# A change to a kernel

A Trainium2 kernel in Tile. Each change is traced through the code before it is run; then its result is given, and at the end why.

## The inputs

From the reference program:

~~~python
kernel_name = 'mk_recurrent_d2_jaxref_r8_4f5700'
~~~

The reference program's inputs, by name, type and shape:

~~~text
L0_attn_x: float32 [16, 256, 128]
L0_attn_Wq: float32 [128, 512]
L0_attn_Wk: float32 [128, 512]
L0_attn_Wv: float32 [128, 128]
L0_attn_Wg: float32 [128, 128]
L0_attn_Wgk1: float32 [128, 16]
L0_attn_Wgk2: float32 [16, 512]
L0_attn_bgk2: float32 [512]
L0_attn_Wo: float32 [128, 128]
L0_attn_gnw: float32 [32]
L0_ffn_Wg: float32 [8, 128]
L0_ffn_W1: float32 [8, 512, 128]
L0_ffn_b1: float32 [8, 512]
L0_ffn_Wo: float32 [128, 256]
L0_ffn_bo: float32 [128]
L1_attn_w_qkv: float32 [128, 384]
L1_attn_w_proj: float32 [128, 128]
L1_ffn_router_w: float32 [16, 128]
L1_ffn_router_bias: float32 [16]
L1_ffn_bank_mag: float32 [16, 128, 256]
L1_ffn_bank_freq: float32 [16, 128, 256]
L1_ffn_bank_phase: float32 [16, 256]
L1_ffn_bank_down: float32 [16, 256, 128]
L1_ffn_norm_w: float32 [128]
~~~

## The kernel

This version passes the check below. Parts that the changes do not touch are left out, as marked.

~~~python
import itertools
import math
from contextlib import ExitStack
import concourse.bass as bass
import concourse.tile as tile
from concourse import mybir
from concourse._compat import with_exitstack
from concourse.masks import make_causal_mask, make_identity, make_upper_triangular
F32 = mybir.dt.float32
I32 = mybir.dt.int32
BF16 = mybir.dt.bfloat16
AF = mybir.ActivationFunctionType
ALU = mybir.AluOpType
AX = mybir.AxisListType
PSUM = bass.MemoryType.PSUM
P = 128
D = 128
SEQ = 256
CH = 64
BT = 512
NTL = BT // P
NSQ = BT // SEQ
GH, DK, DV = 4, 128, 32
LOW = 16
E0, H0 = 8, 256
AH, AD = 16, 8
E1, H1 = 16, 256
CPB = 8
CP0 = 4
NCH1 = E1 * H1 // P
NT32 = 4096 // P
SLT0 = (2 * 4096 + E0 * (P - 1)) // P
SLT = (2 * 4096 + E1 * (P - 1)) // P
DX = D + 2
WROW = 2 * H1 + 2 * D + 2
FILL = 3
RATE = 0.93
NEG = -3.0e38
INV2PI = 1.0 / (2.0 * math.pi)
TWOPI = 6.283185
MAGIC = 12582912.0
LN_EXP = "natural_log_exp_and_others"
TRIG = "silu_and_others"
def bc(ap, shape):
    return ap.to_broadcast(shape)
def ib(ap, n):
    s = list(ap.shape)
    return ap.unsqueeze(len(s)).to_broadcast(s + [n])
# ... lines 49 to 56 left out
):
    nc = tc.nc
    NT = x.shape[0]
    NB = NT // BT
    cst = ctx.enter_context(tc.tile_pool(name="cst", bufs=1, side="left"))
    xv = x.rearrange("(b t p) d -> b p t d", p=P, t=NTL)
    ov = out.rearrange("(b t p) d -> b p t d", p=P, t=NTL)
    xs = [cst.tile([P, NTL, D], F32, tag=f"x{b}", name=f"x{b}") for b in range(NB)]
    xnx = [cst.tile([P, NTL, DX], F32, tag=f"xnx{b}", name=f"xnx{b}") for b in range(NB)]
    xns = [t[:, :, 0:D] for t in xnx]
    xnTs = [cst.tile([P, BT], F32, tag=f"xnT{b}", name=f"xnT{b}") for b in range(NB)]
    s_sbs = [t.rearrange("p (t d) -> p t d", t=NTL) for t in xnTs]
    nc.sync.dma_start(xs[0], xv[0])
    c0 = ctx.enter_context(ExitStack())
    w0p = c0.enter_context(tc.tile_pool(name="wl0", bufs=1, side="right"))
    sb_wq = w0p.tile([P, GH * DK], F32, name="sb_wq")
    sb_wk = w0p.tile([P, GH * DK], F32, name="sb_wk")
    sb_wvg = w0p.tile([P, 2 * D], F32, name="sb_wvg")
    sb_wgk1 = w0p.tile([P, GH * 32], F32, name="sb_wgk1")
    sb_wgk2 = w0p.tile([P, DK], F32, name="sb_wgk2")
    sb_wo = w0p.tile([P, D], F32, name="sb_wo")
    sb_gnw = w0p.tile([P, 1], F32, name="sb_gnw")
    sb_wg0 = w0p.tile([P, E0], F32, name="sb_wg0")
    sb_b1 = w0p.tile([P, E0, 4], F32, name="sb_b1")
    sb_wo0 = w0p.tile([P, H0 // P, D], F32, name="sb_wo0")
    sb_bo = w0p.tile([P, D], F32, name="sb_bo")
# ... lines 83 to 100 left out
    ident = cst.tile([P, P], F32, name="ident")
    make_identity(nc, ident)
    upper = cst.tile([P, P], F32, name="upper")
    make_upper_triangular(nc, upper, val=1.0, diag=True)
    causal = cst.tile([P, P], F32, name="causal")
    make_causal_mask(nc, causal, mask_val=NEG)
    rev = cst.tile([P, 16], F32, name="rev")
    nc.gpsimd.iota(rev, pattern=[[-1, 16]], base=16, channel_multiplier=0, allow_small_or_imprecise_dtypes=True)
    enum = cst.tile([P, 16], F32, name="enum")
    nc.gpsimd.iota(enum, pattern=[[1, 16]], base=0, channel_multiplier=0, allow_small_or_imprecise_dtypes=True)
    hmask = cst.tile([P, 4], F32, name="hmask")
# ... lines 112 to 114 left out
    one16 = cst.tile([P, 1], F32, name="one16")
    nc.vector.tensor_reduce(one16, ident.rearrange("p (s r) -> p r s", s=4)[:, LOW : LOW + 1, :], AX.X, ALU.add)
    eps5 = cst.tile([P, 1], F32, name="eps5")
    nc.gpsimd.memset(eps5, 1e-5)
    eps6 = cst.tile([P, 1], F32, name="eps6")
    nc.gpsimd.memset(eps6, 1e-6)
    rmask = w0p.tile([P, 2 * BT], F32, name="rmask")
    nc.gpsimd.memset(rmask, 1.0)
    nc.gpsimd.memset(rmask[:, 0 : 2 * BT : CH], 0.0)
    blk = w0p.tile([P, P], F32, name="blk")
# ... lines 125 to 127 left out
    ups = cst.tile([P, P], F32, name="ups")
    make_upper_triangular(nc, ups, val=1.0, diag=False)
    ones = cst.tile([P, P], F32, name="ones")
    nc.gpsimd.memset(ones, 1.0)
    tileno = cst.tile([P, 2 * NT32], F32, name="tileno")
    nc.gpsimd.iota(tileno, pattern=[[1, 2 * NT32]], base=0, channel_multiplier=0, allow_small_or_imprecise_dtypes=True)
    place = cst.tile([P, 1], F32, name="place")
    nc.gpsimd.iota(place, pattern=[[0, 1]], base=0, channel_multiplier=1, allow_small_or_imprecise_dtypes=True)
    places = cst.tile([P, P], F32, name="places")
    nc.gpsimd.iota(places, pattern=[[1, P]], base=0, channel_multiplier=0, allow_small_or_imprecise_dtypes=True)
    iot = cst.tile([P, SLT], F32, name="iot")
    nc.gpsimd.iota(iot, pattern=[[1, SLT]], base=0, channel_multiplier=0, allow_small_or_imprecise_dtypes=True)
    slotno = cst.tile([P, SLT], F32, name="slotno")
# ... lines 141 to 143 left out
    toks = [cst.tile([P, slt], I32, name=f"tok{lay}") for lay, slt in ((0, SLT0), (1, SLT))]
    rows = [cst.tile([P, slt], I32, name=f"row{lay}") for lay, slt in ((0, SLT0), (1, SLT))]
    seconds = [cst.tile([P, slt], F32, name=f"second{lay}") for lay, slt in ((0, SLT0), (1, SLT))]
    dram = ctx.enter_context(tc.tile_pool(name="dram", bufs=1, space=bass.MemoryType.DRAM))
    xnds, yds = [], []
    for lay, slt in ((0, SLT0), (1, SLT)):
        xnds.append(dram.tile([4096, DX], F32, name=f"xnd{lay}"))
        yds.append(dram.tile([2 * 4096 + slt * P, D], F32, name=f"yd{lay}"))
    SYNC = mybir.DependencyInfo(mybir.DependencyClass.Sync, mybir.DependencyReason.DATA)
    NOSYNC = mybir.DependencyInfo(mybir.DependencyClass.NoSync, mybir.DependencyReason.DATA)
    bank = dram.tile([E1, P, WROW], F32, name="bank")
    def bank_copies():
        yield nc.sync.dma_start(bank[:, :, 0:H1], freq)
        yield nc.sync.dma_start(bank[:, :, H1 : 2 * H1], mag)
        for c in range(H1 // P):
            cs = slice(2 * H1 + c * D, 2 * H1 + (c + 1) * D)
            yield nc.sync.dma_start(bank[:, :, cs], down[:, c * P : (c + 1) * P, :])
    sb_ph = cst.tile([P, NCH1], F32, name="sb_ph")
# ... lines 162 to 164 left out
    b1n = dram.tile([P, E0, 4], F32, name="b1n")
    nc.vector.tensor_scalar(sb_b1[:, :, 2:4], sb_b1[:, :, 2:4], -1.0, None, ALU.mult)
    nc.sync.dma_start(b1n, sb_b1)
    def staged(gens, ready=lambda b: True):
        gens, live, b = list(gens), [], 0
        while gens or live:
            if gens and ready(b):
                live.append(gens.pop(0))
                b += 1
            live = [g for g in live if next(g, g) is not g]
            yield
    def normed_T(pool, ps, b, on_act=False):
        xb, xn = xs[b], xns[b]
        mv = pool.tile([P, NTL, 2], F32, tag="mv", name="mv", bufs=3)
        for t in range(NTL):
            st = pool.tile([P, 6], F32, tag="st", name="st", bufs=2)
            nc.vector.bn_stats(st, xb[:, t, :])
            nc.vector.bn_aggr(mv[:, t, :], st)
        rs = pool.tile([P, NTL], F32, tag="rs", name="rs", bufs=3)
        nc.scalar.activation(rs, mv[:, :, 1], AF.Ln, bias=eps5)
        nc.scalar.activation(rs, rs, AF.Exp, scale=-0.5)
        if on_act:
            nb = pool.tile([P, NTL], F32, tag="nb", name="nb", bufs=3)
            nc.vector.scalar_tensor_tensor(nb, mv[:, :, 0], -1.0, rs, ALU.mult, ALU.mult)
        yield
        pt = ps[0].tile([P, NTL, P], F32, tag=ps[1], name="ptn")
# ... lines 191 to 202 left out
    def starts(pool, ne):
        rm = pool.tile([P, ne * NT32], F32, tag="rt_rm", name="rm")
        nc.gpsimd.memset(rm, 1.0)
        nc.gpsimd.memset(rm[:, 0 : ne * NT32 : NT32], 0.0)
        return rm
    def top_one(pool, s, ne, oh, m):
        nc.vector.tensor_reduce(m, s, AX.X, ALU.max)
        cand = pool.tile([P, NT32, ne], F32, tag="rt_c", name="rt_c")
        nc.vector.tensor_tensor(cand, s, ib(m, ne), ALU.is_equal)
        nc.vector.tensor_tensor(
            cand, cand, bc(rev[:, 16 - ne : 16].unsqueeze(1), [P, NT32, ne]), ALU.mult
        )
        cm = pool.tile([P, NT32], F32, tag="rt_m", name="rt_m")
        nc.vector.tensor_reduce(cm, cand, AX.X, ALU.max)
        nc.vector.tensor_tensor(oh, cand, ib(cm, ne), ALU.is_equal)
    def route(pool, ps, sc, ne, slt, lay, emap, rm, ptag, tkw):
        w_ = pool.tile([P, 2, NT32], F32, tag="rt_w", name="rt_w")
        w1_, w2_ = w_[:, 0, :], w_[:, 1, :]
        tv1 = pool.tile([P, NT32], F32, tag="rt_t1", name="rt_t1")
        tv2 = pool.tile([P, NT32], F32, tag="rt_t2", name="rt_t2")
        ohs = [pool.tile([P, NT32, ne], F32, tag=f"rt_oh{c}", name=f"rt_oh{c}") for c in range(2)]
# ... lines 224 to 253 left out
        msk = pool.tile([P, ne, NT32], F32, tag="rt_c", name="msk")
        nc.vector.tensor_tensor(msk.rearrange("p e n -> p n e"), ohs[0], ohs[1], ALU.add)
        cin = pool.tile([P, ne, NT32], F32, tag="rt_cin", name="cin")
# ... lines 257 to 260 left out
        pc = ps.tile([P, ne], F32, tag=ptag, name="pc")
        nc.tensor.matmul(pc, ones, cin[:, :, NT32 - 1], start=True, stop=True)
        cnt = pool.tile([P, ne], F32, tag="rt_cnt", name="rt_cnt")
        nc.vector.tensor_copy(cnt, pc)
        yield
        nt = pool.tile([P, ne], F32, tag="rt_nt", name="rt_nt")
        nc.vector.tensor_scalar(nt, cnt, 63.5, 1.0 / P, ALU.add, ALU.mult)
        nc.vector.tensor_scalar(nt, nt, MAGIC, MAGIC, ALU.add, ALU.subtract)
        inc = pool.tile([P, ne], F32, tag="rt_inc", name="rt_inc")
        nc.vector.tensor_tensor_scan(inc, ones[:, :ne], nt, 0.0, ALU.mult, ALU.add)
        base = pool.tile([P, ne], F32, tag="rt_base", name="rt_base")
# ... lines 272 to 274 left out
        rk = ps.tile([P, ne, NT32], F32, tag=ptag, name="rk")
# ... lines 276 to 278 left out
        slot = pool.tile([P, ne, NT32], F32, tag="rt_cin", name="slot")
        nc.vector.tensor_tensor(slot, rk, ib(base, NT32), ALU.add)
        ds = pool.tile([P, 2, NT32], F32, tag="rt_d", name="ds")
# ... lines 282 to 284 left out
        jt = pool.tile([P, 2, NT32], F32, tag="rt_j", name="jt")
# ... lines 286 to 289 left out
        ge = pool.tile([P, slt, ne], F32, tag="rt_ge", name="rt_ge")
        nc.vector.tensor_tensor(ge, bc(inc.unsqueeze(1), [P, slt, ne]), ib(iot[:, :slt], ne), ALU.is_le)
        em = pool.tile([P, slt], F32, tag="rt_em", name="rt_em")
        nc.vector.tensor_reduce(em, ge, AX.X, ALU.add)
        nc.vector.tensor_scalar(em, em, float(ne - 1), None, ALU.min)
        nc.vector.tensor_copy(emap, em[0:1, :])
        yield
        pT = ps.tile([P, 2, slt], F32, name="pT", **tkw)
        NH = NT32 // 4
        for c in range(2):
            for n0 in range(0, NT32, NH):
                ns = slice(n0, n0 + NH)
                ohp = pool.tile([P, NH, P], BF16, tag="rt_op", name="ohp", bufs=2)
                nc.vector.tensor_tensor(ohp, bc(places.unsqueeze(1), [P, NH, P]), ib(ds[:, c, ns], P), ALU.is_equal)
                ohj = pool.tile([P, NH, 2, slt], BF16, tag="rt_oj", name="ohj", bufs=2)
                hi, lo = ohj[:, :, 0, :], ohj[:, :, 1, :]
                nc.vector.tensor_tensor(hi, bc(iot[:, :slt].unsqueeze(1), [P, NH, slt]), ib(jt[:, c, ns], slt), ALU.is_equal)
                nc.scalar.activation(lo, hi, AF.Copy, scale=place)
                yield
                t0 = c * NT32 + n0
                nc.vector.tensor_tensor(hi, hi, ib(tileno[:, t0 : t0 + NH], slt), ALU.mult)
                for n in range(NH):
                    nc.tensor.matmul(
                        pT, ohp[:, n, :], ohj[:, n].rearrange("p a j -> p (a j)"), start=(t0 + n == 0),
                        stop=(t0 + n == 2 * NT32 - 1),
                    )
                yield
        tb = pool.tile([P, 2, slt], F32, tag="rt_tb", name="tb")
        nc.scalar.copy(tb, pT)
        row, tok = tb[:, 0, :], tb[:, 1, :]
        nc.vector.scalar_tensor_tensor(row, row, float(P), tok, ALU.mult, ALU.add)
        nc.vector.tensor_scalar(seconds[lay], row, 4096.0, None, ALU.is_ge)
        nc.vector.scalar_tensor_tensor(toks[lay], seconds[lay], -4096.0, row, ALU.mult, ALU.add)
        yield
        nc.vector.scalar_tensor_tensor(base, cnt, 2.0 * 4096 - 0.5, base, ALU.add, ALU.add)
        nc.vector.tensor_tensor(ge, ib(em, ne), bc(enum[:, :ne].unsqueeze(1), [P, slt, ne]), ALU.is_equal)
        nc.vector.tensor_tensor(ge, ge, bc(base.unsqueeze(1), [P, slt, ne]), ALU.mult)
        nc.vector.tensor_reduce(em, ge, AX.X, ALU.add)
        nc.vector.tensor_tensor(em, em, slotno[:, :slt], ALU.is_lt)
        nc.vector.tensor_tensor(em, em, slotno[:, :slt], ALU.mult)
        nc.vector.tensor_tensor(rows[lay], row, em, ALU.add)
        yield
    gives = ([], [])
    def slot_in(xg, lay, j, i):
        return nc.gpsimd.indirect_dma_start(
            out=xg[:, i, :], out_offset=None, in_=xnds[lay],
            in_offset=bass.IndirectOffsetOnAxis(ap=toks[lay][:, j : j + 1], axis=0),
        )
    def weigh(xg, lay, j0, n):
        return nc.vector.copy_predicated(
            xg[:, :n, D], seconds[lay][:, j0 : j0 + n].bitcast(I32), xg[:, :n, D + 1]
        )
    def slot_out(og, lay, j, i):
        give = nc.gpsimd.indirect_dma_start(
            out=yds[lay], out_offset=bass.IndirectOffsetOnAxis(ap=rows[lay][:, j : j + 1], axis=0),
            in_=og[:, i, :], in_offset=None,
        )
        tc.declare_no_dep(give.ins, group=f"gives{lay}", reason="results of different rows")
        tc.add_to_no_dep_group(f"gives{lay}", give.ins)
        gives[lay].append(give.ins)
        return give
    given, wanted, order, reached, turn = [], [], {}, [], [True]
    def passed(inst):
        reached[:] = [inst.ins.name]
    def behind(inst):
        for name in reached:
            tc.add_manual_dep(inst.ins, name, SYNC, reason="spread over other work")
    def pooled(inst, gives_=False):
        for other, name in order.items():
            if not (gives_ and other):
                tc.add_manual_dep(inst.ins, name, NOSYNC, reason="program order")
        order[gives_] = inst.ins.name
    def give(k):
        for args in given[:k]:
            inst = slot_out(*args)
            behind(inst)
            pooled(inst, True)
        del given[:k]
    def fetch(k):
        for args in wanted[:k]:
            inst = slot_in(*args)
            behind(inst)
            pooled(inst)
        del wanted[:k]
    def spread():
        turn[:] = [not turn[0]]
        if wanted and (turn[0] or not given):
            fetch(1)
        else:
            give(1)
    def results(pool, lay, b, tag="gg"):
        gg = pool.tile([P, 2, NTL, D], F32, tag=tag, name="gg")
        for c in range(2):
            r0 = c * 4096 + b * BT
            got = nc.sync.dma_start(gg[:, c], yds[lay][r0 : r0 + BT, :].rearrange("(t p) d -> p t d", p=P))
            for give in gives[lay]:
                tc.add_manual_dep(got.ins, give.name, SYNC, reason="results in rows")
        return gg
    def tile_expert(emap, j, ne):
        return nc.values_load(
            emap[0:1, j : j + 1], engines=[mybir.EngineType.SP], min_val=0, max_val=ne - 1,
            skip_runtime_bounds_check_because="clamped to the experts",
        )
    emap0 = cst.tile([1, SLT0], I32, name="emap0")
    emap1 = cst.tile([1, SLT], I32, name="emap1")
    w1p = ctx.enter_context(tc.tile_pool(name="wl1", bufs=1, side="left"))
    sb_wr = w1p.tile([P, E1], F32, name="sb_wr")
    sb_br = w1p.tile([P, E1], F32, name="sb_br")
    nc.sync.dma_start(sb_wr, wr)
    nc.gpsimd.dma_start(sb_br, br.partition_broadcast(P))
    sb_wqkv = w1p.tile([P, 3 * D], F32, name="sb_wqkv")
    sb_wproj = w1p.tile([P, D], F32, name="sb_wproj")
    sb_nw = w1p.tile([P, D], F32, name="sb_nw")
# ... lines 403 to 408 left out
    nc.gpsimd.dma_start(sb_nw, normw.partition_broadcast(P))
    c_ps = []
    ccmb = ctx.enter_context(ExitStack())
    ET = mybir.EngineType
    with ExitStack() as cg:
        big = cg.enter_context(tc.tile_pool(name="gbig", bufs=2, side="right"))
        wk_ = cg.enter_context(tc.tile_pool(name="gwk", bufs=2, side="right"))
        p2 = cg.enter_context(tc.tile_pool(name="gp2", bufs=1, space=PSUM))
        ps = cg.enter_context(tc.tile_pool(name="gps", bufs=2, space=PSUM))
        pa = cg.enter_context(tc.tile_pool(name="gpa", bufs=1, space=PSUM))
        a_bufs = []
        for i in range(2):
            a_sb = big.tile([P, GH, P], F32, tag=f"a{i}", name=f"a{i}", bufs=1)
# ... lines 422 to 424 left out
        def decays(b):
            xnT, s_sb = xnTs[b], s_sbs[b]
            p_low = ps.tile([P, BT], F32, tag="ps", name="p_low")
            nc.tensor.matmul(p_low, sb_wgk1, xnT, start=True, stop=True)
            lowT = wk_.tile([P, BT], F32, tag="lowT", name="lowT", bufs=1)
            nc.scalar.activation(lowT, p_low, AF.Identity, bias=one16)
            yield
            eg = big.tile([P, GH, BT], F32, tag="eg", name="eg", bufs=1)
            mid = wk_.tile([P, GH * NTL], F32, tag="mid", name="mid")
            zs, cums, eis = [], [], []
            def logs(u):
                pz = p2.tile([P, 2, BT], F32, tag="p2", name="pz")
                for c in range(2):
                    r = slice(32 * (2 * u + c), 32 * (2 * u + c) + 32)
                    nc.tensor.matmul(pz[:, c], sb_wgk2[r, :], lowT[r, :], start=True, stop=True)
                sp = wk_.tile([P, 2, BT], F32, tag="sp", name="sp")
                nc.scalar.activation(sp, pz, AF.Abs)
                nc.scalar.activation(sp, sp, AF.Exp, scale=-1.0)
                nc.scalar.activation(sp, sp, AF.Ln, bias=1.0)
                zs.append((pz, sp))
            def sums(u):
                pz, sp = zs[u]
                nc.vector.scalar_tensor_tensor(sp, pz, 0.0, sp, ALU.min, ALU.subtract)
                cum = wk_.tile([P, 2, BT], F32, tag="cum", name="cum")
# ... lines 449 to 458 left out
            def scales(u):
                nc.scalar.activation(eg[:, 2 * u : 2 * u + 2], cums[u], AF.Exp, scale=1.0 / 16.0)
                ei = wk_.tile([P, 2, BT], F32, tag="ei", name="ei")
                eis.append(ei)
                nc.scalar.activation(ei, cums[u], AF.Exp, scale=-1.0 / 16.0)
            qg = big.tile([P, GH, BT], F32, tag="qg", name="qg")
            kk = big.tile([P, GH, BT], F32, tag="kk", name="kk")
            def scaled(u, dst_, w_):
                hs = slice(2 * u, 2 * u + 2)
                pq = p2.tile([P, 2, BT], F32, tag="p2", name="pq")
                for c in range(2):
                    h = 2 * u + c
                    nc.tensor.matmul(pq[:, c], w_[:, h * DK : (h + 1) * DK], xnT, start=True, stop=True)
                if dst_ is qg:
                    passed(nc.vector.scalar_tensor_tensor(qg[:, hs], pq, DK**-0.5, eg[:, hs], ALU.mult, ALU.mult))
                else:
                    passed(nc.vector.tensor_tensor(kk[:, hs], pq, eis[u], ALU.mult))
# ... lines 476 to 493 left out
            v = wk_.tile([P, NTL, D], F32, tag="v", name="v")
            pv = ps.tile([P, NTL, D], F32, tag="ps", name="pv")
# ... lines 496 to 498 left out
            far = wk_.tile([P, GH, NSQ], F32, tag="far", name="far")
# ... lines 500 to 503 left out
            kg = big.tile([P, GH, NSQ, P], F32, tag="kg", name="kg", bufs=1)
# ... lines 505 to 508 left out
            pg = ps.tile([P, BT], F32, tag="ps", name="pg")
            nc.tensor.matmul(pg, sb_wvg[:, D : 2 * D], xnT, start=True, stop=True)
            sg = wk_.tile([P, BT], F32, tag="sg", name="sg")
# ... lines 512 to 517 left out
        def mixed(b):
            qg, kk, kg, v, sg, s_sb = held.pop(b)
            po = pa.tile([P, BT], F32, tag="po", name="po")
            for s in range(NSQ):
                for t in (2 * s, 2 * s + 1):
                    pA = ps.tile([P, GH, P], F32, tag="ps", name="pA")
# ... lines 524 to 530 left out
                pf = ps.tile([P, GH, P], F32, tag="ps", name="pf0")
# ... lines 532 to 534 left out
                a_off = wk_.tile([P, GH, P], F32, tag="aoff", name="aoff")
# ... lines 536 to 554 left out
            sq = wk_.tile([P, BT], F32, tag="sq", name="sq")
            nc.scalar.activation(sq, po, AF.Square)
            yield
            pss = ps.tile([P, BT], F32, tag="ps", name="pss")
# ... lines 559 to 562 left out
            yT = wk_.tile([P, BT], F32, tag="sq", name="yT")
# ... lines 564 to 566 left out
            p_s = ps.tile([P, NTL, D], F32, tag="ps", name="p_s")
# ... lines 568 to 572 left out
        def gated():
            for b in range(NB + 1):
                both = [decays(b)] if b < NB else []
                both += [mixed(b - 1)] if b else []
                while both:
                    for g in list(both):
                        if next(g, both) is both:
                            both.remove(g)
                        else:
                            yield
        def normed0(b, pn):
            yield from normed_T(wk_, (pn, "n"), b)
            pl = pn.tile([P, NTL, E0], F32, tag="n", name="plg")
            for t in range(NTL):
                nc.tensor.matmul(pl[:, t, :], xnTs[b][:, t * P : (t + 1) * P], sb_wg0, start=True, stop=True)
            nc.scalar.copy(sc0[:, b * NTL : (b + 1) * NTL, :], pl)
            yield
        def experts0(hp, pe_):
            batches = [(j0, min(CP0, SLT0 - j0)) for j0 in range(0, SLT0, CP0)]
            def loads(j0, n):
                wts, nbs = [], []
                for j in range(j0, j0 + n):
                    reg = tile_expert(emap0, j, E0)
                    wt = hp.tile([P, 2 * H0], F32, tag="wt0", name="wt0", bufs=6)
                    nc.sync.dma_start(wt, w1[:, bass.ds(reg, 1), :].rearrange("p e h -> p (e h)"))
                    nb = hp.tile([P, 4], F32, tag="nb0", name="nb0", bufs=8)
                    nc.sync.dma_start(nb, b1n[:, bass.ds(reg, 1), :].rearrange("p e h -> p (e h)"))
                    wts.append(wt)
                    nbs.append(nb)
                return wts, nbs
            def rows_in(j0, n):
                xg = hp.tile([P, CP0, DX], F32, tag="xg0", name="xg0", bufs=4)
                wanted.extend((xg, 0, j0 + i, i) for i in range(n))
                return xg
            def turned(xg, n):
                pt = pe_.tile([P, CP0, P], F32, tag="pe", name="pxt0", bufs=1)
                for i in range(n):
                    nc.tensor.transpose(pt[:, i, :], xg[:, i, 0:D], ident)
                xgT = hp.tile([P, CP0, P], F32, tag="xgT0", name="xgT0")
                nc.scalar.copy(xgT[:, :n, :], pt[:, :n, :])
                return xgT
# ... lines 614 to 619 left out
            for k, (j0, n) in enumerate(batches):
# ... lines 621 to 628 left out
                for i in range(n):
                    pf = pe_.tile([P, 4, P], F32, tag="pf", name="pf0", bufs=2)
# ... lines 631 to 634 left out
                    sg = hp.tile([P, 2, P], F32, tag="sg0", name="sg0", bufs=3)
# ... lines 636 to 641 left out
                    gt = hp.tile([P, 2, P], F32, tag="gt0", name="gt0", bufs=6)
                    for f in pend:
                        f()
                    def gate(i=i, pf=pf, sg=sg, gt=gt):
                        for c in range(2):
                            passed(nc.vector.scalar_tensor_tensor(
                                gt[:, c, :], pf[:, c, :], nbs[i][:, c : c + 1], sg[:, c, :], ALU.add, ALU.mult
                            ))
# ... lines 650 to 659 left out
                pe = pe_.tile([P, CP0, D], F32, tag="pe", name="pe0", bufs=1)
# ... lines 661 to 663 left out
                og = hp.tile([P, CP0, D], F32, tag="og0", name="og0")
                nc.vector.tensor_tensor(og[:, :n, :], pe[:, :n, :], bc(sb_bo.unsqueeze(1), [P, n, D]), ALU.add)
                weigh(xg, 0, j0, n)
                passed(nc.vector.tensor_tensor(og[:, :n, :], og[:, :n, :], ib(xg[:, :n, D], D), ALU.mult))
                given.extend((og, 0, j0 + i, i) for i in range(n))
                yield
            give(len(given))
        def combined(b):
            gg = results(cmb, 0, b)
            both = c_ps[0].tile([P, NTL, D], F32, tag=c_ps[1], name="both")
            for c in range(2):
                nc.tensor.matmul(both, ident, gg[:, c], start=(c == 0), stop=(c == 1))
            acc = cmb.tile([P, NTL, D], F32, tag="acc", name="acc")
            sl = cmb.tile([P, NTL, D], F32, tag="sl", name="sl")
            nc.scalar.activation(sl, both, AF.Exp, scale=-1.0)
            nc.scalar.activation(sl, sl, AF.Ln, bias=1.0)
            nc.scalar.activation(sl, sl, AF.Exp, scale=-1.0)
            nc.vector.tensor_tensor(acc, both, s_sbs[b], ALU.mult)
            yield
            nc.vector.tensor_tensor(sl, sl, acc, ALU.mult)
            nc.vector.tensor_tensor(xs[b], xs[b], sl, ALU.add)
            yield from normed_T(cmb, c_ps, b, True)
            pl = c_ps[0].tile([P, NTL, E1], F32, tag=c_ps[1], name="plg1")
            for t in range(NTL):
                nc.tensor.matmul(pl[:, t, :], xnTs[b][:, t * P : (t + 1) * P], sb_wr, start=True, stop=True)
            nc.vector.tensor_tensor(
                sc1[:, b * NTL : (b + 1) * NTL, :], pl, bc(sb_br.unsqueeze(1), [P, NTL, E1]), ALU.add
            )
            yield
        main = gated()
        with tc.manual_schedule(engines={ET.Activation, ET.PE, ET.DVE, ET.SP}):
            nc.scalar.preload_act_table_set(LN_EXP)
            with tc.tile_pool(name="gpn", bufs=2, space=PSUM) as pn, tc.tile_pool(name="grt", bufs=1, side="left") as rt:
                sc0 = rt.tile([P, NT32, E0], F32, name="sc0")
# ... lines 698 to 701 left out
                first = itertools.chain(
                    staged(normed0(b, pn) for b in range(1, NB)),
                    route(rt, pn, sc0, E0, SLT0, 0, emap0, rm0, "n", {"tag": "nT", "bufs": 1}),
                )
                for i, _ in enumerate(first):
                    if i % 2 or i >= NB:
                        next(main)
            hp0 = ExitStack()
            hp = hp0.enter_context(tc.tile_pool(name="ghp", bufs=2, side="right"))
            pe_ = hp0.enter_context(tc.tile_pool(name="gpe", bufs=1, space=PSUM))
            due = 0.0
            for _ in experts0(hp, pe_):
                spread()
                due += 1.0 / RATE
                while due >= 1.0:
                    due -= 1.0
                    next(main, None)
                    spread()
            hp0.close()
            cmb = ccmb.enter_context(tc.tile_pool(name="cmb", bufs=2, side="left"))
            sc1 = cmb.tile([P, NT32, E1], F32, name="sc1", bufs=1)
            with tc.tile_pool(name="gpc", bufs=2, space=PSUM) as pc_:
                c_ps[:] = [pc_, "pc"]
                cstream = staged([combined(b) for b in range(NB)], lambda b: b in mixed_)
                for _ in main:
                    next(cstream, None)
    c0.close()
    scale = 1.0 / math.sqrt(AD)
    with ExitStack() as c1:
        kp = c1.enter_context(tc.tile_pool(name="l1keep", bufs=1, side="right"))
        sb_wqk = []
        for name, c0_ in (("q", 0), ("k", D)):
            wa = kp.tile([P, 4, 32], F32, name=f"w{name}a")
            wb = kp.tile([P, 4, 32], F32, name=f"w{name}b")
# ... lines 736 to 740 left out
        mrow = kp.tile([P, 4], F32, name="mrow")
# ... lines 742 to 744 left out
        qmask = kp.tile([P, 4], F32, name="qmask")
# ... lines 746 to 748 left out
        identb = kp.tile([P, P], BF16, name="identb")
        nc.vector.tensor_copy(identb, ident)
        mq = kp.tile([P, P], BF16, name="mq")
# ... lines 752 to 755 left out
        for i in range(3):
            ng = kp.tile([P, 4, 32], F32, name=f"negm{i}")
            nc.vector.memset(ng, 0.0)
            negms.append(ng)
        for i in range(2):
            va = kp.tile([P, NTL, 4, 32], F32, name=f"va{i}")
            vb = kp.tile([P, NTL, 4, 32], F32, name=f"vb{i}")
# ... lines 763 to 766 left out
        def attention():
            NQ = NT32
            kept, qms, prs, yxs, ys, yTs, mxs = ({} for _ in range(7))
            def setup(b):
                xnT = xnTs[b]
                qT, kT = [None, None], [None, None]
                km = wk_.tile([P, 4, BT], F32, tag="km", name="km")
                kept[b] = (qT, kT, km, vas[b % 2], vbs[b % 2])
                def q_part(i):
                    pq = ps.tile([P, BT], F32, tag="ps", name="pq1")
                    nc.tensor.matmul(pq, wqs[i], xnT, start=True, stop=True)
                    qT[i] = wk_.tile([P, BT], F32, tag=f"qT{i}", name=f"qT{i}")
                    if early:
                        nc.scalar.copy(qT[i], pq)
                    else:
                        passed(nc.vector.tensor_copy(qT[i], pq))
                def k_part(i):
                    pk = ps.tile([P, BT], F32, tag="ps", name="pk1")
                    nc.tensor.matmul(pk, wks[i], xnT, start=True, stop=True)
                    kT[i] = wk_.tile([P, BT], F32, tag=f"kT{i}", name=f"kT{i}")
                    nc.scalar.activation(kT[i], pk, AF.Identity, bias=hmask[:, 3:4])
                    for j in range(2):
                        nc.vector.tensor_scalar(km[:, 2 * i + j, :], kT[i], hmask[:, j : j + 1], None, ALU.mult)
                def values():
                    pv = ps.tile([P, NTL, D], F32, tag="ps", name="pv1")
                    for t in range(NTL):
                        nc.tensor.matmul(
                            pv[:, t, :], xnT[:, t * P : (t + 1) * P], sb_wqkv[:, 2 * D : 3 * D], start=True, stop=True
                        )
                    va, vb = vas[b % 2], vbs[b % 2]
                    nc.vector.tensor_copy(va[:, :, :, 0:16], pv[:, :, 0:64].rearrange("p t (s r) -> p t s r", s=4))
                    nc.scalar.copy(vb[:, :, :, 0:16], pv[:, :, 64:P].rearrange("p t (s r) -> p t s r", s=4))
                return [lambda: k_part(0), lambda: q_part(0), lambda: k_part(1), lambda: q_part(1), values]
            def scores_q(i, u, kt):
# ... lines 801 to 806 left out
                S = pS.tile([P, 2, 4, P], F32, tag="S", name="Sq")
# ... lines 808 to 821 left out
                def maxima():
                    if diag and qi:
                        mxs[u] = wk_.tile([P, 2, 4], F32, tag="mx", name="mx", bufs=4)
                        passed(nc.vector.tensor_reduce(mxs[u], S, AX.X, ALU.max, negate=True))
                    else:
                        passed(nc.vector.tensor_reduce(ng, S, AX.X, ALU.max, negate=True))
                        if qi:
                            nc.vector.tensor_tensor(ng, ng, mxs.pop(u), ALU.min)
                later.append(maxima)
            def scores_k(i, u, kt, after):
# ... lines 832 to 834 left out
                if kt not in prs.setdefault(i, {}):
                    prs[i][kt] = wk_.tile([P, 4, 4, P], F32, tag="pr", name="pr", bufs=3)
                pr = prs[i][kt][:, 2 * u : 2 * u + 2]
                tk = slice((t - qi + kt) * P, (t - qi + kt + 1) * P)
                S = pS.tile([P, 2, 4, P], F32, tag="S", name="Sk")
# ... lines 840 to 849 left out
                def exps():
                    nc.scalar.activation(pr, S, AF.Exp, scale=scale)
                    if kt == qi:
                        pr_ = pr.rearrange("p s j q -> p (s j) q")
                        pooled(nc.gpsimd.affine_select(
                            pr_, pr_, pattern=[[0, 8], [1, P]], compare_op=ALU.is_ge, fill=0.0, base=0,
                            channel_multiplier=-1,
                        ))
                after.append(exps)
            def both(i, i2, u, kt, after):
                gens = [scores_q(i, u, kt)] if i < NQ else []
                gens += [scores_k(i2, 1 - u, kt, after)] if 0 <= i2 < NQ else []
                while gens:
                    gens = [g for g in gens if next(g, g) is not g]
            def queries(i):
# ... lines 865 to 867 left out
                pq = ps.tile([P, 2, P], F32, tag="ps", name="pqm")
# ... lines 869 to 873 left out
                qm = qms[i] = wk_.tile([P, 4, P], F32, tag="qm", name="qm")
# ... lines 875 to 878 left out
            def weighted(i):
# ... lines 880 to 882 left out
                yx = ps.tile([P, 4, P], F32, tag="ps", name="yx")
# ... lines 884 to 892 left out
                yt = yxs[i] = wk_.tile([P, 4, P], F32, tag="yt", name="yt")
                later.append(lambda: nc.scalar.copy(yt, yx) if early else passed(nc.vector.tensor_copy(yt, yx)))
            def normed(i):
                b, t = i // NTL, i % NTL
                yt = yxs.pop(i)
                pt = ps.tile([P, 4, P], F32, tag="ps", name="pyt1")
# ... lines 899 to 901 left out
                if t == 0:
                    ys[b] = wk_.tile([P, NTL, 4, 4, AD], F32, tag="y", name="y1", bufs=1)
                y = ys[b]
                def divided():
                    rec = wk_.tile([P, 4, 4], F32, tag="rec", name="rec")
                    nc.vector.reciprocal(rec, pt4[:, :, :, 16])
                    for j in range(2):
                        passed(nc.vector.tensor_tensor(
                            y[:, t, j::2], pt4[:, j::2, :, j * AD : (j + 1) * AD], ib(rec[:, j::2, :], AD), ALU.mult
                        ))
                later.append(divided)
            def turned(b):
                yf = ys.pop(b).rearrange("p t j s d -> p t (j s d)")
                pt = ps.tile([P, NTL, P], F32, tag="ps", name="pyT1")
                for t in range(NTL):
                    nc.tensor.transpose(pt[:, t, :], yf[:, t, :], ident)
                yTs[b] = wk_.tile([P, NTL, P], F32, tag="yT", name="yT1", bufs=1)
                nc.scalar.copy(yTs[b], pt)
            def projected(b):
                yT = yTs.pop(b)
                p_s = ps.tile([P, NTL, D], F32, tag="ps", name="p_s1")
                for t in range(NTL):
                    nc.tensor.matmul(p_s[:, t, :], yT[:, t, :], sb_wproj, start=True, stop=True)
                nc.scalar.copy(s_sbs[b], p_s)
                done.add(b)
            for f in setup(0):
                yield 0, f
            for i in range(NQ + 6):
# ... lines 930 to 957 left out
                for f in fill:
                    yield 0, f
                qms.pop(i - 2, None)
                yield 2, None
        def weights_of(j0, n):
            wts = []
            for j in range(j0, j0 + n):
                reg = tile_expert(emap1, j, E1)
                wt = hp.tile([P, WROW], F32, tag="wt", name="wt", bufs=CPB + 1)
                nc.sync.dma_start(wt, bank[bass.ds(reg, 1)].rearrange("e p w -> p (e w)"))
                wts.append(wt)
            return wts
        def rows_of(j0, n):
            xg = hp.tile([P, n, DX], F32, tag="xg", name="xg")
            wanted.extend((xg, 1, j0 + i, i) for i in range(n))
            return xg
        def experts(j0, n, wts, xg, fill):
            vs, ths, xgTs = [], [], []
            for i0 in range(0, n, 4):
                n4 = min(4, n - i0)
                pt = pf_.tile([P, 4, P], F32, tag="pf", name="pxt")
                for i in range(n4):
                    nc.tensor.transpose(pt[:, i, :], xg[:, i0 + i, 0:D], ident)
                xgT = hp.tile([P, 4, P], F32, tag="xgT", name="xgT", bufs=3)
# ... lines 982 to 985 left out
            for i0 in range(0, n, 2):
                m = 2 * min(2, n - i0)
                pf = pf_.tile([P, 4, P], F32, tag="pf", name="pf")
# ... lines 989 to 993 left out
                z = hp.tile([P, 4, P], F32, tag="z", name="z", bufs=2)
# ... lines 995 to 999 left out
                v = hp.tile([P, 4, P], F32, tag="v", name="vt", bufs=CPB // 2 + 1)
# ... lines 1001 to 1010 left out
            for i0 in range(0, n, 2):
                m = 2 * min(2, n - i0)
                pm = pf_.tile([P, 4, P], F32, tag="pf", name="pm")
# ... lines 1014 to 1019 left out
                th = hp.tile([P, 4, P], F32, tag="th", name="th", bufs=CPB // 2 + 1)
# ... lines 1021 to 1034 left out
            og = hp.tile([P, n, D], F32, tag="og", name="og", bufs=1)
            for i0 in range(0, n, 4):
                n4 = min(4, n - i0)
                fill(1)
                pe = pf_.tile([P, 4, D], F32, tag="pf", name="pe1")
# ... lines 1040 to 1045 left out
                nc.vector.tensor_tensor(
                    og[:, i0 : i0 + n4, :], pe[:, 0:n4, :], ib(xg[:, i0 : i0 + n4, D], D), ALU.mult
                )
                given.extend((og, 1, j0 + i, i) for i in range(i0, i0 + n4))
        def finished(b):
            gg = results(hp, 1, b, "xg")
            yield
            acc = hp.tile([P, NTL, D], F32, tag="v", name="acc1", bufs=CPB // 2 + 1)
            nc.vector.tensor_tensor(acc, gg[:, 0], gg[:, 1], ALU.add)
            sq = hp.tile([P, NTL, D], F32, tag="th", name="sq1", bufs=CPB // 2 + 1)
            ss = hp.tile([P, NTL], F32, tag="ss", name="ss1")
            for t in range(NTL):
                nc.scalar.activation(sq[:, t, :], acc[:, t, :], AF.Square, accum_out=ss[:, t : t + 1])
            nc.scalar.activation(ss, ss, AF.Ln, bias=eps6, scale=1.0 / D)
            nc.scalar.activation(ss, ss, AF.Exp, scale=-0.5)
            yield
            for t in range(NTL):
                nc.vector.scalar_tensor_tensor(
                    acc[:, t, :], acc[:, t, :], ss[:, t : t + 1], sb_nw, ALU.mult, ALU.mult
                )
            nc.scalar.activation(sq, acc, AF.Exp, scale=-1.0)
            nc.scalar.activation(sq, sq, AF.Ln, bias=1.0)
            nc.scalar.activation(sq, sq, AF.Exp, scale=-1.0)
            nc.vector.tensor_tensor(acc, acc, s_sbs[b], ALU.mult)
            yield
            nc.vector.tensor_tensor(sq, sq, acc, ALU.mult)
            nc.vector.tensor_tensor(sq, xs[b], sq, ALU.add)
            nc.sync.dma_start(ov[b], sq)
            yield
        wk_ = c1.enter_context(tc.tile_pool(name="l1wk", bufs=2, side="right"))
        pS = c1.enter_context(tc.tile_pool(name="l1pS", bufs=2, space=PSUM))
        ps = c1.enter_context(tc.tile_pool(name="l1ps", bufs=2, space=PSUM))
        pf_ = c1.enter_context(tc.tile_pool(name="l1pf", bufs=2, space=PSUM))
        pieces, ahead, later, done, early = attention(), [], [], set(), [True]
        def fill(n, exps=True):
            k = 0
            while k < n:
                spread()
                kind, f = ahead.pop() if ahead else next(pieces, (3, None))
                if kind != 1:
                    while later:
                        later.pop(0)()
                if kind == 3:
                    return False
                if kind == 1 and not exps:
                    ahead.append((kind, f))
                    return True
                if f is not None:
                    f()
                k += kind == 0
            return True
        ET = mybir.EngineType
        with tc.manual_schedule(engines={ET.Activation, ET.PE, ET.DVE, ET.SP}):
            nc.scalar.preload_act_table_set(LN_EXP)
            c_ps[:] = [pf_, "pf"]
            for _ in cstream:
                fill(3)
            with tc.tile_pool(name="rt1", bufs=1) as rt1:
                for _ in route(rt1, pf_, sc1, E1, SLT, 1, emap1, starts(rt1, E1), "pf", {"tag": "pf"}):
                    fill(1)
            ccmb.close()
            early.clear()
            hp = c1.enter_context(tc.tile_pool(name="l1h", bufs=2))
            batches = [(j0, min(CPB, SLT - j0)) for j0 in range(0, SLT, CPB)]
            got = weights_of(*batches[0]), rows_of(*batches[0])
            fetch(len(wanted))
            for k, (j0, n) in enumerate(batches):
                now, got = got, None
                if k + 1 < len(batches):
                    got = rows_of(*batches[k + 1])
                experts(j0, n, *now, fill)
                fetch(len(wanted))
                if got:
                    got = weights_of(*batches[k + 1]), got
# ... lines 1120 to 1125 left out
_OUT = ((16, 256, 128), "float32")
# ... lines 1127 to 1154 left out
def kernel(**inputs):
# ... lines 1156 to 1159 left out
    for name, a in _laid_out(inputs).items():
        arrays[f"in_{name}_dram"] = a
        args.append(
            nc.dram_tensor(f"in_{name}_dram", a.shape, mybir.dt.from_np(a.dtype), kind="ExternalInput").ap()
        )
    o = nc.dram_tensor("out_0_dram", (16 * 256, D), F32, kind="ExternalOutput").ap()
# ... lines 1166 to 1170 left out
~~~

## The check

Each version is built for the chip and then run in the instruction-level simulator with its race detector on. The run must end, and the outputs must be finite and agree with the reference within bounds. A version can fail by a data race, a semaphore race, a deadlock, NaN or inf, wrong values, a read of memory that it has not written, or a refusal by the build. The simulator fills memory that was never written with NaN and refuses most reads of bytes that still belong to an earlier tile. Tile gives a tile its slot at its first write; tiles of one tag take their slots in the order in which the code first writes them, while other ready work may be reordered; a deadlock over slots is found when the kernel is built.

## Change 1, to the kernel above

~~~diff
--- before.py
+++ after.py
@@ -34,7 +34,7 @@
 DX = D + 2
 WROW = 2 * H1 + 2 * D + 2
 FILL = 3
-RATE = 0.93
+RATE = 0.85
 NEG = -3.0e38
 INV2PI = 1.0 / (2.0 * math.pi)
 TWOPI = 6.283185
@@ -293,7 +293,7 @@
         nc.vector.tensor_reduce(em, ge, AX.X, ALU.add)
         nc.vector.tensor_scalar(em, em, float(ne - 1), None, ALU.min)
         nc.vector.tensor_copy(emap, em[0:1, :])
-        yield
+        yield "experts"
         pT = ps.tile([P, 2, slt], F32, name="pT", **tkw)
         NH = NT32 // 4
         for c in range(2):
@@ -302,12 +302,13 @@
                 ohp = pool.tile([P, NH, P], BF16, tag="rt_op", name="ohp", bufs=2)
                 nc.vector.tensor_tensor(ohp, bc(places.unsqueeze(1), [P, NH, P]), ib(ds[:, c, ns], P), ALU.is_equal)
                 ohj = pool.tile([P, NH, 2, slt], BF16, tag="rt_oj", name="ohj", bufs=2)
-                hi, lo = ohj[:, :, 0, :], ohj[:, :, 1, :]
+                lo = ohj[:, :, 1, :]
+                hi = pool.tile([P, NH, slt], BF16, tag="rt_oh", name="hi", bufs=2)
                 nc.vector.tensor_tensor(hi, bc(iot[:, :slt].unsqueeze(1), [P, NH, slt]), ib(jt[:, c, ns], slt), ALU.is_equal)
                 nc.scalar.activation(lo, hi, AF.Copy, scale=place)
                 yield
                 t0 = c * NT32 + n0
-                nc.vector.tensor_tensor(hi, hi, ib(tileno[:, t0 : t0 + NH], slt), ALU.mult)
+                nc.vector.tensor_tensor(ohj[:, :, 0, :], hi, ib(tileno[:, t0 : t0 + NH], slt), ALU.mult)
                 for n in range(NH):
                     nc.tensor.matmul(
                         pT, ohp[:, n, :], ohj[:, n].rearrange("p a j -> p (a j)"), start=(t0 + n == 0),
@@ -320,7 +321,7 @@
         nc.vector.scalar_tensor_tensor(row, row, float(P), tok, ALU.mult, ALU.add)
         nc.vector.tensor_scalar(seconds[lay], row, 4096.0, None, ALU.is_ge)
         nc.vector.scalar_tensor_tensor(toks[lay], seconds[lay], -4096.0, row, ALU.mult, ALU.add)
-        yield
+        yield "tokens"
         nc.vector.scalar_tensor_tensor(base, cnt, 2.0 * 4096 - 0.5, base, ALU.add, ALU.add)
         nc.vector.tensor_tensor(ge, ib(em, ne), bc(enum[:, :ne].unsqueeze(1), [P, slt, ne]), ALU.is_equal)
         nc.vector.tensor_tensor(ge, ge, bc(base.unsqueeze(1), [P, slt, ne]), ALU.mult)
@@ -408,6 +409,7 @@
             nc.sync.dma_start(sb_wproj[r : r + 32, :], wpa[j])
     nc.gpsimd.dma_start(sb_nw, normw.partition_broadcast(P))
     c_ps = []
+    csc1 = ctx.enter_context(ExitStack())
     ccmb = ctx.enter_context(ExitStack())
     ET = mybir.EngineType
     with ExitStack() as cg:
@@ -670,15 +672,14 @@
             give(len(given))
         def combined(b):
             gg = results(cmb, 0, b)
-            both = c_ps[0].tile([P, NTL, D], F32, tag=c_ps[1], name="both")
-            for c in range(2):
-                nc.tensor.matmul(both, ident, gg[:, c], start=(c == 0), stop=(c == 1))
+            yield
             acc = cmb.tile([P, NTL, D], F32, tag="acc", name="acc")
+            nc.vector.tensor_tensor(acc, gg[:, 0], gg[:, 1], ALU.add)
             sl = cmb.tile([P, NTL, D], F32, tag="sl", name="sl")
-            nc.scalar.activation(sl, both, AF.Exp, scale=-1.0)
+            nc.scalar.activation(sl, acc, AF.Exp, scale=-1.0)
             nc.scalar.activation(sl, sl, AF.Ln, bias=1.0)
             nc.scalar.activation(sl, sl, AF.Exp, scale=-1.0)
-            nc.vector.tensor_tensor(acc, both, s_sbs[b], ALU.mult)
+            nc.vector.tensor_tensor(acc, acc, s_sbs[b], ALU.mult)
             yield
             nc.vector.tensor_tensor(sl, sl, acc, ALU.mult)
             nc.vector.tensor_tensor(xs[b], xs[b], sl, ALU.add)
@@ -704,7 +705,7 @@
                     route(rt, pn, sc0, E0, SLT0, 0, emap0, rm0, "n", {"tag": "nT", "bufs": 1}),
                 )
                 for i, _ in enumerate(first):
-                    if i % 2 or i >= NB:
+                    if i % 2:
                         next(main)
             hp0 = ExitStack()
             hp = hp0.enter_context(tc.tile_pool(name="ghp", bufs=2, side="right"))
@@ -718,13 +719,17 @@
                     next(main, None)
                     spread()
             hp0.close()
+            psc1 = csc1.enter_context(tc.tile_pool(name="psc1", bufs=1, side="left"))
+            sc1 = psc1.tile([P, NT32, E1], F32, name="sc1")
             cmb = ccmb.enter_context(tc.tile_pool(name="cmb", bufs=2, side="left"))
-            sc1 = cmb.tile([P, NT32, E1], F32, name="sc1", bufs=1)
             with tc.tile_pool(name="gpc", bufs=2, space=PSUM) as pc_:
                 c_ps[:] = [pc_, "pc"]
                 cstream = staged([combined(b) for b in range(NB)], lambda b: b in mixed_)
-                for _ in main:
-                    next(cstream, None)
+                for _ in cstream:
+                    for _ in range(3):
+                        next(main, None)
+                    if next(main, main) is main:
+                        break
     c0.close()
     scale = 1.0 / math.sqrt(AD)
     with ExitStack() as c1:
@@ -963,12 +968,12 @@
             wts = []
             for j in range(j0, j0 + n):
                 reg = tile_expert(emap1, j, E1)
-                wt = hp.tile([P, WROW], F32, tag="wt", name="wt", bufs=CPB + 1)
+                wt = hx.tile([P, WROW], F32, tag="wt", name="wt", bufs=CPB + 1)
                 nc.sync.dma_start(wt, bank[bass.ds(reg, 1)].rearrange("e p w -> p (e w)"))
                 wts.append(wt)
             return wts
         def rows_of(j0, n):
-            xg = hp.tile([P, n, DX], F32, tag="xg", name="xg")
+            xg = hx.tile([P, n, DX], F32, tag="xg", name="xg")
             wanted.extend((xg, 1, j0 + i, i) for i in range(n))
             return xg
         def experts(j0, n, wts, xg, fill):
@@ -1048,7 +1053,7 @@
                 )
                 given.extend((og, 1, j0 + i, i) for i in range(i0, i0 + n4))
         def finished(b):
-            gg = results(hp, 1, b, "xg")
+            gg = results(hx, 1, b, "xg")
             yield
             acc = hp.tile([P, NTL, D], F32, tag="v", name="acc1", bufs=CPB // 2 + 1)
             nc.vector.tensor_tensor(acc, gg[:, 0], gg[:, 1], ALU.add)
@@ -1073,6 +1078,7 @@
             nc.sync.dma_start(ov[b], sq)
             yield
         wk_ = c1.enter_context(tc.tile_pool(name="l1wk", bufs=2, side="right"))
+        hx = c1.enter_context(tc.tile_pool(name="l1hx", bufs=2, side="right"))
         pS = c1.enter_context(tc.tile_pool(name="l1pS", bufs=2, space=PSUM))
         ps = c1.enter_context(tc.tile_pool(name="l1ps", bufs=2, space=PSUM))
         pf_ = c1.enter_context(tc.tile_pool(name="l1pf", bufs=2, space=PSUM))
@@ -1100,14 +1106,18 @@
             c_ps[:] = [pf_, "pf"]
             for _ in cstream:
                 fill(3)
+            ccmb.close()
+            batches = [(j0, min(CPB, SLT - j0)) for j0 in range(0, SLT, CPB)]
             with tc.tile_pool(name="rt1", bufs=1) as rt1:
-                for _ in route(rt1, pf_, sc1, E1, SLT, 1, emap1, starts(rt1, E1), "pf", {"tag": "pf"}):
+                for step in route(rt1, pf_, sc1, E1, SLT, 1, emap1, starts(rt1, E1), "pf", {"tag": "pf"}):
+                    if step == "experts":
+                        got = weights_of(*batches[0]), rows_of(*batches[0])
+                    if step == "tokens":
+                        fetch(4)
                     fill(1)
-            ccmb.close()
+            csc1.close()
             early.clear()
             hp = c1.enter_context(tc.tile_pool(name="l1h", bufs=2))
-            batches = [(j0, min(CPB, SLT - j0)) for j0 in range(0, SLT, CPB)]
-            got = weights_of(*batches[0]), rows_of(*batches[0])
             fetch(len(wanted))
             for k, (j0, n) in enumerate(batches):
                 now, got = got, None
~~~

### Trace

1. The hunks in order.
- `RATE` 0.93 to 0.85: more steps of `main` per step of `experts0`.
- `route` yields `"experts"` after `emap` is written and `"tokens"` after `toks[lay]` is written.
- The one-hot `hi` moves from `ohj[:, :, 0, :]` to its own BF16 tile, tag `rt_oh`, bufs 2. The product goes to `ohj[:, :, 0, :]`.
- A new stack `csc1` holds the pool `psc1` with `sc1` [128, 32, 16]. `sc1` leaves `cmb`.
- `combined` adds on DVE instead of two identity matmuls, and yields once after `results`.
- The first interleave steps `main` only at odd `i`. The tail loop is driven by `cstream`, with four steps of `main` per trip.
- `wt` and `xg` move to the pool `hx`, bufs 2, right side. `results` in `finished` uses `hx`.
- `ccmb.close()` moves before `rt1`. The first batch's `weights_of` and `rows_of` are called at `"experts"`, and `fetch(4)` at `"tokens"`. `csc1.close()` follows.

2. One-hot tile. Does every byte of `ohj` get written before the matmul? `lo` is written by `nc.scalar.activation(lo, hi, AF.Copy, scale=place)`, and the first half by the `tensor_tensor` into `ohj[:, :, 0, :]`. Both cover [128, 8, slt], so the matmul reads written bytes. `hi` is written by `is_equal` before either read. Tag `rt_oh` differs from `rt_oh0` and `rt_oh1`. Its two slots serve two readers within one trip, and the third trip's write is ordered behind them. The values fit BF16 as before: 0/1 times numbers up to 63 or 127. Layer 1 has `SLT` = (8192 + 2032) // 128 = 79, so each tile is 8·79·2 = 1264 bytes, a small growth.

3. `combined`. The new add writes `acc` from two SBUF views of `gg` that both start at partition 0. `sl` reads `acc`, then `acc` is multiplied in place by `s_sbs[b]`. Each dependency is on a tile, so Tile places the waits. Could the two buffers of `gg` fail across the new yield? `staged` steps live generators in order: at a trip, the older one reads its `gg` before the younger one allocates. At the trip that starts b + 1, b reads first; b + 2's `gg` comes later than b's last read. Two buffers suffice.

4. Stack order of pools. Left side: `w1p`, then `psc1`, then `cmb`. `ccmb.close()` pops `cmb`, `rt1` is opened and closed above `psc1`, then `csc1.close()` pops `psc1`. `route` reads `sc1` inside that span, so the scores outlive `cmb`. `hx` lies on the right above `wk_`, and both live until `c1` closes. This nesting is clean.

5. Space. `hx` holds 9·770·4 = 27720 bytes of `wt` and 2·8·130·4 = 8320 bytes of `xg`, which `hp` held before. The late phase therefore keeps its sum. In the `rt1` phase `hx` is added to it, while `hp` with `v`, `th`, `z`, `xgT` and `og` does not exist yet. The whole total cannot be formed from the printed lines.

6. Tail loop. `for _ in cstream` breaks once `next(main, main) is main`; the variable `cstream` keeps the generator alive, and the later `for _ in cstream: fill(3)` resumes it. `cstream` now gets one step per four of `main`. Does attention's `setup(0)` read `xnTs[0]` before `combined(0)` has rewritten it? That depends on how many steps of `main` remain, and the yields of `decays`, `mixed`, `experts0` and `normed_T` are left out. The question stays open as a risk of wrong values.

7. Early weights. At `"experts"`, `nc.vector.tensor_copy(emap, em[0:1, :])` has been issued. `tile_expert(emap1, j, E1)` then reads columns 0 to 7, all written. The `bank` reads depend on `bank_copies`, whose call is left out.

8. Early rows. `rows_of(*batches[0])` does not issue a gather; it does `wanted.extend((xg, 1, j0 + i, i) for i in range(n))`, eight entries. The gather reads `toks[lay][:, j : j + 1]` with `lay` = 1. Who writes `toks[1]`? The printed writer is `nc.vector.scalar_tensor_tensor(toks[lay], ...)`, right before `yield "tokens"`. Is anything able to drain `wanted` between the two yields?

9. After `step == "experts"` the same trip calls `fill(1)`. Its loop starts with `k = 0`, and the first statement is `spread()`. There, `if wanted and (turn[0] or not given): fetch(1)`. `given` was emptied by `give(len(given))` at the end of `experts0`, and nothing printed adds to it before `experts(...)` of layer 1. So `not given` is true whatever `turn` holds, and `fetch(1)` runs at once: `slot_in(xg, 1, 0, 0)` with `toks[1][:, 0:1]`.

10. By hand. Between `"experts"` and `"tokens"` the loops `c` in 0..1 and `n0` in 0, 8, 16, 24 yield twice each, sixteen trips.
- Trip of `"experts"`: entry 0 is gathered, column 0 of `toks[1]`.
- The next trip: entry 1. A middle trip: entry 4.
- By the eighth trip all eight entries are gone; a `fill(1)` that passes kinds 1 or 2 drains more than one.
- At `"tokens"`, `fetch(4)` finds an empty list.
All eight gathers precede the write of `toks[1]` in program order.

11. Can Tile put the gather behind the later write? Dependencies follow the order of the code; a write after a read is ordered behind the read, not the reverse. `behind` only adds edges to an already passed instruction, and `pooled` keeps the order of the Pool queue. Before the change, `rows_of` came after `route` had ended, so `toks[1]` was always written. The tile `tok1` comes from `cst` and its first printed write is the late one. The offsets are therefore bytes that no instruction has written. Lines 141 to 143 precede the creation of `toks` and cannot fill it.

12. Weighing. The certain fault is the gather through unwritten `toks[1]` offsets, issued by `spread()` inside `fill(1)`; it holds on every schedule. Even if some unseen line had filled the tile, the first batch would gather wrong rows. The possible lag of `combined(0)` behind `setup(0)` is earlier in the code but unproven, and ranks second. The forecast is a read of never-written memory.

Verdict before the run: it reads memory that it has not written, or goes out of bounds (chance of passing: 4 in 100).

### Result

The version read memory that it had not written, or went out of bounds.

~~~text
RuntimeError: Attempt to read data for sbuf tensor tok1_180 (id: 60) accessed memory that's uninitialized
~~~

## Trying a fix

Step 9 found this: the unwritten tensor `tok1_180` is `toks[1]`, read by the gather of `slot_in`. The repair queues the first batch's rows only at `"tokens"`. The weights can stay at `"experts"`, since of what `route` writes they need only `emap1`.

~~~diff
--- before.py
+++ after.py
@@ -1112,6 +1112,7 @@
                 for step in route(rt1, pf_, sc1, E1, SLT, 1, emap1, starts(rt1, E1), "pf", {"tag": "pf"}):
                     if step == "experts":
-                        got = weights_of(*batches[0]), rows_of(*batches[0])
+                        got = weights_of(*batches[0])
                     if step == "tokens":
+                        got = got, rows_of(*batches[0])
                         fetch(4)
                     fill(1)
~~~

With `wanted` empty until `toks[1]` is written, every gather of layer 1 follows that write. `fetch(4)` takes four of the eight entries, and `spread` or the later `fetch(len(wanted))` takes the rest. The pair in `got` keeps its order for `experts`. Pools and tile counts stay as they were. The open risk is that `setup(0)` precedes the last steps of `combined(0)`, which the first fault could hide; left-out yields decide it. Chance of passing: 79 in 100.

The patched version passed the check.

The run confirms the repair in the simulator; the patched version was not run on a chip. The patch cures the fault and adds no wait beyond the data's own order. It gives up only the queueing of rows at `"experts"`, which was never valid; the early weights and `fetch(4)` stay. The first batch's rows could also be queued after `route` ends, at the cost of that early fetch. The forecast's doubt about `setup(0)` rested on left-out yields, as it says.

## Why change 1 failed

The rule comes from the code: queueing into `wanted` permits issue at any following `spread()`, and a later write cannot feed an earlier read. Before the change, `rows_of` ran after `route` had ended, which protected the same lines.

A chip would be harmed too, by the code's order: the gathers would take leftover SBUF bytes as row numbers and could fetch wrong rows. The Trainium skill's page on debugging hangs adds that a DMA at an invalid address can abort. Not run.

The trace in hindsight. Steps 8 to 11 hold and decided it. The recount agrees: `SLT` is 79, a tile of `hi` is 1264 bytes, the nine of `wt` hold 27720 and the two of `xg` 8320. The open doubts are settled for the check by the patched version, which keeps all those lines: step 6's order of `combined(0)` and `setup(0)`, step 5's space total, and step 7's early weight reads. Step 6 rested on left-out yields and was marked open; step 7 rested on the left-out call of `bank_copies`.

To carry over. When a change queues work earlier in a list that another helper drains, find the earliest drain that can issue each queued instruction, and check that everything the instruction reads, the gather offsets included, has been written before that point in the order of the code.
